# A change to a kernel

A Trainium2 kernel in raw Bass. Each change is traced through the code before it is run; then its result is given, and at the end why.

## The inputs

From the reference program:

~~~python
kernel_name = 'mk_decoder_postln_d2_seqx_r8_9ce74a'
~~~

The reference program's inputs, by name, type and shape:

~~~text
x: float32 [128, 64, 128]
ctx_1024: float32 [128, 64, 128]
itok_SxS2_0_2016: int32 [64, 64]
fside_BxSxS2_0: float32 [128, 64, 64]
mask_BxSxS2_ff0: float32 [128, 64, 64]
L0_attn_Wqkv_w: float32 [384, 128]
L0_attn_Wqkv_b: float32 [384]
L0_attn_conv_w: float32 [128, 128, 3]
L0_attn_conv_b: float32 [128]
L0_attn_out_w: float32 [128, 128]
L0_attn_out_b: float32 [128]
L0_xattn_igate_w: float32 [8, 384]
L0_xattn_igate_b: float32 [8]
L0_xattn_fgate_w: float32 [8, 384]
L0_xattn_fgate_b: float32 [8]
L0_xattn_rpe: float32 [2017, 128]
L0_xattn_ln_w: float32 [128]
L0_xattn_ln_b: float32 [128]
L0_ffn_ln1_g: float32 [128]
L0_ffn_ln1_b: float32 [128]
L0_ffn_Wqkv: float32 [128, 384]
L0_ffn_Wproj: float32 [128, 128]
L0_ffn_ln2_g: float32 [128]
L0_ffn_ln2_b: float32 [128]
L0_ffn_Wgate: float32 [128, 8]
L0_ffn_W1: float32 [8, 128, 512]
L0_ffn_b1: float32 [8, 512]
L0_ffn_W2: float32 [8, 512, 128]
L0_ffn_b2: float32 [8, 128]
L1_attn_wq: float32 [128, 128]
L1_attn_wk: float32 [128, 32]
L1_attn_wv: float32 [128, 32]
L1_attn_wo: float32 [128, 128]
L1_xattn_Wq: float32 [128, 128]
L1_xattn_bq: float32 [128]
L1_xattn_Wk: float32 [128, 128]
L1_xattn_bk: float32 [128]
L1_xattn_Wv: float32 [128, 128]
L1_xattn_bv: float32 [128]
L1_xattn_Wo: float32 [128, 128]
L1_xattn_bo: float32 [128]
L1_ffn_Wr: float32 [128, 16]
L1_ffn_br: float32 [16]
L1_ffn_W1: float32 [16, 128, 128]
L1_ffn_b1: float32 [16, 128]
L1_ffn_g1: float32 [16, 128]
L1_ffn_be1: float32 [16, 128]
L1_ffn_W2: float32 [16, 128, 128]
L1_ffn_b2: float32 [16, 128]
~~~

## The kernel

This version passes the check below. Parts that the changes do not touch are left out, as marked.

~~~python
from contextlib import ExitStack
from typing import NamedTuple
import numpy as np
import concourse.bass as bass
from concourse import mybir
F32 = mybir.dt.float32
BF16 = mybir.dt.bfloat16
I32 = mybir.dt.int32
U32 = mybir.dt.uint32
ACT = mybir.ActivationFunctionType
ALU = mybir.AluOpType
AX = mybir.AxisListType.X
P = 128
S = 64
D = 128
NB = P // S
H = 16
HD = D // H
MH = 8
MD = D // MH
NR = 2
V = 4
U = 2
CREDIT = 2
UN = 4
E0, F0 = 8, 4
E1 = 16
# ... lines 28 to 31 left out
SCALE = HD ** -0.5
# ... lines 33 to 62 left out
    at, out = 0, {}
# ... lines 64 to 67 left out
def build(nc, T, out):
    B = T["x"].shape[0]
    NT = B * S // P
# ... lines 71 to 73 left out
    with ExitStack() as ctx:
# ... lines 75 to 90 left out
        ident, ident16, causal16 = const("ident"), const16("ident16"), const16("causal16")
        scores_ps = ps("scores_ps", [P, U, NR, 512])
        turned_ps = ps("turned_ps", [P, 2, 512])
        heads_ps = ps("heads_ps", [P, 512])
        desk_ps = ps("desk_ps", [P, 512])
# ... lines 96 to 98 left out
        def both(name, n, dt=F32):
# ... lines 100 to 103 left out
        k_raw, q_ring = sb("k_raw", [P, P]), sb("q_ring", [P, U, P])
        x_T, q_T, o_T, ctx_o, y = both("x_T", P), both("q_T", P), both("o_T", P), both("ctx_o", D), both("y", D)
        turned, probs = both("turned", H * S), both("probs", H * S)
        k_bd, v_bd = both("k_bd", H // NR * P), both("v_bd", 8 * NB * 2 * (HD + 1))
        row_max, recip = both("row_max", H), both("recip", H)
# ... lines 109 to 128 left out
        k_ring = k_bd + [shared[:, 1024 * k:1024 * k + 1024] for k in range(2)]
# ... lines 130 to 134 left out
        c_in, c_two, hop_in = both("c_in", D), both("c_two", NB * D), both("hop_in", MH * S)
        c_T = both("c_T", P)
# ... lines 137 to 149 left out
        b_sum, xn, r4 = both("b_sum", D), both("xn", D), both("r4", D)
        h_T = both("h_T", P)
        rope_c, rope_s, rope_k = both("rope_c", 2 * P), both("rope_s", 2 * P), both("rope_k", P)
# ... lines 153 to 181 left out
        l_w = sb("l_w", [P, 6, D])
        c_w = sb("c_w", [P, 4, D])
        c_col, c_row = sb("c_col", [P, 4]), sb("c_row", [P, D])
        rt_w, rt_row = sb("rt_w", [P, E1]), sb("rt_row", [P, E1])
        got, got_at, got_w = both("got", 2 * D), both("got_at", 2, U32), both("got_w", 2)
        fm_in, fm = both("fm_in", 2 * S), both("fm", S)
        x5, x6 = both("x5", D), both("x6", D)
        x4, x5b = ([g_diag[u][:, D * k:D * k + D] for k in range(UN)] for u in range(U))
        x5_T, b_v = h_T, [a[:, 0:8 * NB * 2 * (HD + 1)] for a in decay]
        x6_T, b_q, b_k = ([hop_in[u][:, P * k:P * k + P] for u in range(U)] for k in range(3))
        part_sum, x4_raw, a_sum = h_mid, z, y
# ... lines 193 to 197 left out
        logits1 = sb("logits1", [P, NT, E1])
# ... lines 199 to 204 left out
        zeroed = sem("constants_set")
# ... lines 206 to 213 left out
        q1_copied, k_staged, v_copied = (sem(k) for k in ("q1_copied", "k_staged", "v_copied"))
# ... lines 215 to 225 left out
        c_loaded = [sem(f"c_loaded{u}") for u in range(U)]
# ... lines 227 to 237 left out
        got_loaded, x6_stored = ([sem(f"{k}{u}") for u in range(U)] for k in ("got_loaded", "x6_stored"))
# ... lines 239 to 253 left out
        class Signal(NamedTuple):
# ... lines 255 to 257 left out
            def of(self, n, k=None):
                k = self.per if k is None else k
                if isinstance(n, int) and not 0 <= n < NT:
                    return self.sem, self.start + (0 if n < 0 else self.per * NT)
                return self.sem, self.start + self.per * n + k
# ... lines 263 to 271 left out
        def attention(a, tiles, shift_start, shift_per):
            return Attention(Signal(sc_ready[a], tiles), Signal(sub_ready[a], shift_start, shift_per), Signal(exp_ready[a], 2 * tiles, 2),
                             Signal(tr_ready[a], 2 * tiles, 2), Signal(tr_copied[a], 2 * tiles, 2), Signal(pv_ready[a], tiles),
                             Signal(ctx_ready[a], 2 * tiles, 2), Signal(ct_ready[a], tiles))
        def first(name, per=1):
            return Signal(sem(name), 0, per)
        def again(signal, per=1):
            return Signal(signal.sem, signal.start + signal.per * NT, per)
        xc_turned, xc_copied, xb_added, gates_ready, gated, block_done, soft_done, csum_ready, g_spread, gm_ready = (
            first(k) for k in ("xc_turned", "xc_copied", "xb_added", "gates_ready", "gated", "block_done", "soft_done", "csum_ready",
                               "g_spread", "gm_ready"))
        m_spread, m_scored, m_v_ready, m_turned, m_copied, m_weighed = (
            first(k) for k in ("m_spread", "m_scored", "m_v_ready", "m_turned", "m_copied", "m_weighed"))
        m_shift, decayed, mixed, h_squared, m_rstd = (
            first("m_shift", 5), first("decayed", 2), first("mixed", 19), first("h_squared"), first("m_rstd", 4))
        xn_turned, xn_copied, f_roped, f_rotated, f_added, f_spread, f_values, f_v_copied = (
            first(k, 2 if k == "f_added" else 1) for k in ("xn_turned", "xn_copied", "f_roped", "f_rotated", "f_added", "f_spread",
                                                          "f_values", "f_v_copied"))
        f_o_copied, f_out, f_norm, f_rstd, r4_added, h_turned, h_copied, f_logits, f_logits_copied = (
            first(k, 5 if k == "f_norm" else 1) for k in ("f_o_copied", "f_out", "f_norm", "f_rstd", "r4_added", "h_turned", "h_copied",
                                                         "f_logits", "f_logits_copied"))
        a3 = attention(1, NT, 4 * NT, 4)
        x4_turned, x5_turned, x6_turned, c_turned = again(xc_turned), Signal(conv_ready, NT), again(gates_ready), again(csum_ready)
        x4_copied, x5_copied, x6_copied, c_copied = again(xc_copied), Signal(q2_copied, NT), again(m_v_ready), again(m_copied)
        a_roped, a_values, b_values = again(f_roped), Signal(val_ready, NT), again(f_values)
        a_v_copied, b_v_copied = Signal(v_copied, NT), again(f_v_copied)
        b_keys, b_k_copied, b_query, b_q_copied = again(m_scored), Signal(k_staged, NT), again(m_turned), Signal(q1_copied, NT)
        logits_ready, logits_copied = again(f_logits), again(f_logits_copied)
        out_ready = [again(m_weighed), again(f_out)]
        o_copied = [Signal(pad_copied, NT), Signal(oT_copied, NT)]
        norms = [again(mixed, 7), again(m_shift, 5), again(f_norm, 5)]
# ... lines 303 to 309 stand in the diff
        rows0, rows1 = dram("rows0", [NSLOT0, D]), dram("rows1", [NSLOT1, D])
        moe0, moe1 = dram("moe0", [NSLOT0, D]), dram("moe1", [NSLOT1, D])
        c_flat = T["ctx_1024"].rearrange("b s d -> (b s) d")
        x1 = dram("x1", [B * S, D])
# ... lines 314 to 353 left out
        def tile_rows(a, n):
            return a[bass.ds(n * P, P), :]
        W_READY = 5
        PUT_LOADS = 16 * NT // U // PUT
        X4_LOADS, SIDE_LOADS = RING + PUT_LOADS + 16 * NT, RING + PUT_LOADS + 24 * NT
        def live(n):
            return not isinstance(n, int) or 0 <= n < NT
        def after(eng, *signals):
            counts = [n if isinstance(n, int) else eng.to_reg(n) for _, n in signals]
            for (signal, _), n in zip(signals, counts):
                if not isinstance(n, int) or n > 0:
                    eng.wait_ge(signal, n)
# ... lines 366 to 389 left out
        def _(sp):
# ... lines 391 to 487 left out
            def load_slots(q, u):
                sp.wait_ge(s["e_turned"], q + 1)
                sp.dma_start(e_in[u], in0[bass.ds(q, 1)].rearrange("q p n -> p (q n)")).then_inc(e_in_loaded[u], 16)
            def store_slots(q, u):
                sp.wait_ge(s["e_out_done"], q + 3)
                sp.dma_start(out0[bass.ds(q, 1)].rearrange("q p n -> p (q n)"), e_out[u]).then_inc(e_stored[u], 16)
# ... lines 494 to 504 left out
            for u in range(U):
                sp.sem_inc(x6_stored[u], 16)
            fs_flat = T["fside_BxSxS2_0"].rearrange("b s t -> (b s) t")
            mask_flat = T["mask_BxSxS2_ff0"].rearrange("b s t -> (b s) t")
            def load_x4(n, u):
                after(sp, norms[0].of(n - 2, 2))
                sp.dma_start(x_in[u], tile_rows(r4_dram, n)).then_inc(in_loaded[u], 16)
            def load_side(n, u):
                after(sp, c_turned.of(n - 2), fm_added.of(n - 2))
                sp.dma_start(c_in[u], tile_rows(c_flat, n)).then_inc(c_loaded[u], 16)
                sp.dma_start(fm_in[u][:, 0:S], tile_rows(fs_flat, n)).then_inc(c_loaded[u], 16)
# ... lines 516 to 528 stand in the diff
            for u in range(U):
                sp.sem_inc(o_stored[u], 16)
                sp.sem_inc(z_stored[u], 16)
            load_puts(PAIRS // PUT, x6_dram)
            def load6(q, w):
                sp.wait_ge(s["o_turned"], q + 1)
                sp.dma_start(o_in[w].rearrange("p (i d) -> p i d", i=2),
                             rows1[bass.ds(q * 2 * P, 2 * P), :].rearrange("(i p) d -> p i d", p=P))\
# ... lines 537 to 550 left out
            def load7(t, u):
                sp.wait_ge(s["c1_done"], t + u + 1)
                sp.dma_start(x_in[u], tile_rows(x6_dram, t + u)).then_inc(z_loaded[u], 16)
            def store7(t, u):
                sp.wait_ge(s["ln_done"], LAST_LN + t + u + 3)
                sp.dma_start(tile_rows(out.rearrange("b s d -> (b s) d"), t + u), x_out[u]).then_inc(z_stored[u], 16)
# ... lines 557 to 568 left out
        def _(pe):
# ... lines 570 to 639 left out
            def period(i, j):
# ... lines 641 to 659 left out
                if live(i - 2):
                    pe.wait_ge(oT_copied, i - 1)
                    pe.matmul(heads_of[1][:, 256:384], o_T[1], a_w[:, 6, :], start=True, stop=True,
                              skip_group_check=True).then_inc(s["out_done"], 1)
# ... lines 664 to 683 left out
            with pe.Fori(0, S // U) as r:
                v = U * r
                for u in range(U):
                    pe.wait_ge(hx_loaded[u], 8 * v + 16)
                    pe.wait_ge(desk_empty, HOP_DESK + v + u + 1)
                    pe.transpose(desk_ps[:, 0:B], hx_in[u][0:B], ident[0:B, 0:B]).then_inc(desk_full, 1)
                    keep_busy(SPARE_HOPS)
                for u in range(U):
# ... lines 692 to 697 left out
                    for g in range(NR):
                        last = pe.matmul(scores_ps[0:B, u, g, 0:4 * S], hx_T[u][64 * g:64 * g + 64, 0:B],
                                         hop_bd[u][64 * g:64 * g + 64, :], start=True, stop=True,
                                         skip_group_check=True)
                    last.then_inc(s["hop_done"], 1)
# ... lines 703 to 721 stand in the diff
                after(pe, at.exped.of(n, g + 1))
                for k in range(4):
                    hp = 4 * g + k
                    last = pe.transpose(scores_ps[:, a, g, P * k:P * k + P], probs[a][:, P * hp:P * hp + P], ident)
                last.then_inc(at.turned.sem, 1)
            def weigh5(at, a, v):
                for hp in range(8):
                    for b in range(NB):
                        last = pe.matmul(heads_of[a][S * b:S * b + S, 18 * hp:18 * hp + 18],
                                         turned[a][:, P * hp + S * b:P * hp + S * b + S],
                                         v[:, 36 * hp + 18 * b:36 * hp + 18 * b + 18], start=True, stop=True,
                                         skip_group_check=True)
                last.then_inc(at.weighed.sem, 1)
            def turn_ctx5(at, a, n):
                after(pe, at.ctx.of(n))
                pe.transpose(heads_of[a][:, 384:512], ctx_o[a], ident).then_inc(at.ctx_turned.sem, 1)
            def values5(src_T, w, at):
                wv = w.rearrange("p (g h c) -> p h g c", g=8, h=2)
                for b in range(NB):
                    for par in range(2):
                        last = pe.matmul(desk_ps[S * par:S * par + S, at + S * b:at + S * b + S], src_T[:, S * b:S * b + S],
                                         wv[:, par], start=True, stop=True, skip_group_check=True)
                return last
            mix_ps = heads_of[0]
            def period(i, j):
# ... lines 747 to 764 left out
                if live(i - 1):
                    after(pe, mixed.of(i - 1), f_logits_copied.of(i - 5), f_v_copied.of(i - 2))
                    pe.transpose(desk_ps[:, 0:P], xn[1 - u], ident).then_inc(xn_turned.sem, 1)
                if live(i - 3):
                    turn_ctx5(a3, 1, i - 3)
                if live(i + 7):
# ... lines 771 to 773 left out
                    pe.transpose(mix_ps[:, P:2 * P], c_in[1 - u], ident).then_inc(xc_turned.sem, 1)
# ... lines 775 to 781 left out
                if live(i - 1):
                    after(pe, xn_copied.of(i - 1), m_shift.of(i + 1, 2), f_rotated.of(i - 2))
                    for k in range(4):
                        last = pe.matmul(heads_ps[:, P * k:P * k + P], f_w[:, k, :], h_T[1 - u], start=True, stop=True,
                                         skip_group_check=True)
                    last.then_inc(f_roped.sem, 1)
                    values5(h_T[1 - u], f_w[:, 4, :], 0).then_inc(f_values.sem, 1)
                if live(i + 7):
                    after(pe, xc_copied.of(i + 7))
                    for k, src in enumerate((xT_ring, cT_ring, cT_ring)):
                        last = pe.matmul(mix_ps[:, 0:16], src[(j + 7) % 8], g_w[:, k, :], start=(k == 0), stop=(k == 2),
                                         skip_group_check=True)
                    last.then_inc(gates_ready.sem, 1)
                if live(i - 4):
                    after(pe, f_norm.of(i - 4), f_v_copied.of(i - 1), f_logits_copied.of(i - 5))
                    pe.transpose(desk_ps[:, 0:P], x_out[u], ident).then_inc(h_turned.sem, 1)
# ... lines 798 to 800 left out
                if live(i + 1):
                    after(pe, m_shift.of(i + 1))
                    for k in range(4):
                        last = pe.transpose(scores_ps[:, 0, 0, P * k:P * k + P], probs[0][:, P * k:P * k + P], ident)
                    last.then_inc(m_turned.sem, 1)
                if live(i - 4):
                    after(pe, h_copied.of(i - 4))
# ... lines 808 to 815 stand in the diff
                    for g in range(4):
                        for b in range(NB):
                            at = g * 4 * (MD + 1) + b * 2 * (MD + 1)
                            last = pe.matmul(mix_ps[S * b:S * b + S, 2 * (MD + 1) * g:2 * (MD + 1) * (g + 1)],
                                             turned[0][:, P * g + S * b:P * g + S * b + S],
                                             m_vbd[1 - u][:, at:at + 2 * (MD + 1)], start=True, stop=True,
                                             skip_group_check=True)
# ... lines 823 to 835 left out
            with pe.Fori(0, E0 // 2) as r:
                for i in range(2 * GE):
# ... lines 838 to 850 left out
                    bank = (heads_ps, desk_ps)[u]
                    for f in range(F0):
                        pe.wait_ge(gelu_done, F0 * q + f + 1 + F0)
                        for j in range(J):
                            last = pe.matmul(bank[:, P * j:P * j + P], e_mid[u][:, f, P * j:P * j + P],
                                             e_w2[w][:, f, :], start=(f == 0 and j == 0),
                                             stop=(f == F0 - 1 and j == J - 1), skip_group_check=True)
# ... lines 858 to 861 left out
            def project5(a, n, w):
                after(pe, o_copied[a].of(n))
                pe.matmul(heads_of[a][:, 256:384], o_T[a], w, start=True, stop=True, skip_group_check=True)\
# ... lines 865 to 933 stand in the diff
            def experts_of(q):
                return [pe.value_load(expert_of[0:1, bass.ds(2 * q + i, 1)], min_val=0, max_val=E1 - 1) for i in range(2)]
            def cols(i):
# ... lines 937 to 942 left out
            def layer(q, w, bank, src, weights, biases, waits, done):
# ... lines 944 to 969 left out
        def _(act):
# ... lines 971 to 974 left out
            act.wait_ge(zeroed, U + 1)
# ... lines 976 to 1042 left out
            def exp5(at, a, n, g, scale):
                after(act, at.shift.of(n, at.shift.per // 2 * (g + 1)))
                half = probs[a][:, 512 * g:512 * g + 512]
                act.activation(half, half, ACT.Exp, scale=scale).then_inc(at.exped.sem, 1)
            def copy5(at, a, n, g):
                after(act, at.turned.of(n, g + 1))
                act.activation(turned[a][:, 512 * g:512 * g + 512], scores_ps[:, a, g, :], ACT.Identity)\
                   .then_inc(at.copied.sem, 1)
            def copy_values5(dst, at):
                vv = dst.rearrange("p (g b h c) -> p g b h c", g=8, b=NB, h=2)
                src = desk_ps[:, at:at + P].rearrange("p (b g c) -> p g b c", b=NB, g=8)
                for par in range(2):
                    rows = slice(S * par, S * par + S)
                    last = act.activation(vv[rows, :, :, par, 0:HD], src[rows], ACT.Identity)
                return last
            def period(i, j):
# ... lines 1059 to 1087 left out
                if live(i + 1):
# ... lines 1089 to 1091 left out
                    act.activation(floor[1 - u], cmax[1 - u], ACT.Exp, scale=-1.0).then_inc(decayed.sem, 1)
                if live(i - 1):
                    after(act, f_values.of(i - 1))
                    copy_values5(v_bd[1 - u], 0).then_inc(f_v_copied.sem, 1)
# ... lines 1096 to 1099 left out
                if j4 == 1 and live(i + 3):
# ... lines 1101 to 1103 left out
                    act.activation(soft4[:], exp_abs4[:], ACT.Ln, bias=1.0).then_inc(soft_done.sem, 2)
                if live(i + 1):
                    after(act, m_turned.of(i + 1), m_weighed.of(i))
                    act.activation(turned[0][:, 0:512], scores_ps[:, 0, 0, :], ACT.Identity).then_inc(m_copied.sem, 1)
# ... lines 1108 to 1117 left out
            with act.Fori(0, E0 // 2) as r:
                for i in range(2 * GE):
# ... lines 1120 to 1122 left out
                    for f in range(F0):
                        act.wait_ge(up_done, F0 * q + f + 1)
                        act.activation(e_mid[u][:, f, :], scores_ps[:, f // 2, f % 2, 0:GS], ACT.Gelu,
                                       bias=e_b1[w][:, f:f + 1]).then_inc(gelu_done, 1)
            act.wait_ge(late, 16 * len(late_loads))
            act.wait_ge(w_ready, W_READY + 2)
# ... lines 1129 to 1185 stand in the diff
            def period(i, j, live_pair):
                w = j % 2
                if live_pair(i):
                    experts = [act.value_load(expert_of[0:1, bass.ds(2 * i + k, 1)], min_val=0, max_val=E1 - 1)
                               for k in range(2)]
                    after(act, (s["o_down"], i + 1), (s["o_hturned"], i + 3))
                    for k, e in enumerate(experts):
                        cols = slice(P * k, P * k + P)
                        last = act.activation(o_g_T[w][:, cols], scores_ps[:, w, 1, cols], ACT.Gelu,
                                              scale=o_g[:, bass.ds(e, 1)], bias=o_b[:, bass.ds(e, 1)])
# ... lines 1196 to 1198 left out
        def _(dve):
# ... lines 1200 to 1288 left out
            def stats5(sig, at, k, n, u, src):
                after(dve, sig.of(n, at))
                dve.bn_stats(n_stat[:, k, u, :], src).then_inc(sig.sem, 1)
                after(dve, (w_turned, 1), sig.of(n, at + 1))
                dve.bn_aggr(n_mv[:, k, u, :], n_stat[:, k, u, :]).then_inc(sig.sem, 1)
                after(dve, sig.of(n, at + 2))
                dve.tensor_scalar(n_veps[:, k, u, :], n_mv[:, k, u, 1:2], EPS_LN, None, ALU.add).then_inc(sig.sem, 1)
            def apply5(sig, k, u, dst, src, *waits):
                after(dve, *waits)
                dve.tensor_scalar(dst, src, n_mv[:, k, u, 0:1], n_rstd[:, k, u, :], ALU.subtract, ALU.mult)\
                   .then_inc(sig.sem, 1)
            def divide5(at, a, n):
                after(dve, at.weighed.of(n))
                hv = heads_of[a][:, 0:144].rearrange("p (g c) -> p g c", g=H)
                dve.reciprocal(recip[a], hv[:, :, HD]).then_inc(at.ctx.sem, 1)
                after(dve, at.ctx.of(n, 1))
                dve.tensor_tensor(ctx_o[a].rearrange("p (g c) -> p g c", g=H), hv[:, :, 0:HD],
                                  recip[a].unsqueeze(2).broadcast_to([P, H, HD]), ALU.mult).then_inc(at.ctx.sem, 1)
            def shift5(at, a, n, g):
                sc = scores_ps[:, a, g, :].rearrange("p (h t) -> p h t", t=S)
                best = row_max[a][:, 8 * g:8 * g + 8]
                dve.tensor_reduce(best, sc, AX, ALU.max).then_inc(at.shift.sem, 1)
                after(dve, at.shift.of(n, 2 * g + 1))
                dve.tensor_tensor(probs[a][:, 512 * g:512 * g + 512].rearrange("p (h t) -> p h t", t=S), sc,
                                  best.unsqueeze(2).broadcast_to([P, 8, S]), ALU.subtract).then_inc(at.shift.sem, 1)
            def rope5(sig, u):
                qk = heads_ps[:].rearrange("p (g r n) -> p r g n", g=2, n=P)
                for k, (dst, table) in enumerate(((rope_c, "cos"), (rope_s, "sin"))):
                    last = dve.tensor_tensor(dst[u].rearrange("p (g n) -> p g n", g=2), qk[:, k],
                                             const(table).unsqueeze(1).broadcast_to([P, 2, P]), ALU.mult)
                last.then_inc(sig.sem, 1)
# ... lines 1320 to 1541 left out
            def combine(n, u, rows, count, loads, dst):
                dve.wait_ge(count, loads)
                dve.wait_ge(s["weights_got"], n + 2)
                dve.scalar_tensor_tensor(y[u], rows[:, 0:D], got_w[u][:, 0:1], x_in[u], ALU.mult, ALU.add)\
                   .then_inc(s["c1_done"], 1)
                dve.wait_ge(s["c1_done"], n + 2)
                dve.scalar_tensor_tensor(dst[u], rows[:, D:2 * D], got_w[u][:, 1:2], y[u], ALU.mult, ALU.add)\
                   .then_inc(s["c2_done"], 1)
# ... lines 1550 to 1565 stand in the diff
                dve.scalar_tensor_tensor(part_sum[u], got[u][:, 0:D], got_w[u][:, 0:1], x_in[u], ALU.mult, ALU.add)\
                   .then_inc(norms[0].sem, 1)
                after(dve, norms[0].of(n, 2))
                dve.scalar_tensor_tensor(x4_raw[u], got[u][:, D:2 * D], got_w[u][:, 1:2], part_sum[u], ALU.mult, ALU.add)\
# ... lines 1570 to 1608 stand in the diff
            route(2, E1, logits1, False)
            dve.sem_inc(routed, 1)
            def cols(i):
                return slice(P * i, P * i + P)
            def period(i, j, live_pair):
# ... lines 1614 to 1617 left out
                if live_pair(i - 2):
                    after(dve, (s["o_down"], i + 1), (o_stored[w], 8 * (i - 2 - w) + 16))
                    dve.tensor_copy(o_out[w], (heads_ps, desk_ps)[w][:, 0:2 * P]).then_inc(s["o_out_done"], 1)
# ... lines 1621 to 1656 left out
        def _(pool):
# ... lines 1658 to 1698 left out
            def rstd5(sig, k, u):
                pool.tensor_tensor(n_rstd[:, k, u, :], n_veps[:, k, u, :], minus_half[:, 0:1], ALU.pow).then_inc(sig.sem, 1)
            def spread5(dst, src, table):
                heads = dst.shape[1] // P
                return pool.tensor_tensor(dst.rearrange("p (h t) -> p h t", t=P), src.unsqueeze(1).broadcast_to([P, heads, P]),
                                          const(table).unsqueeze(2).broadcast_to([P, heads, P]), ALU.mult)
# ... lines 1705 to 1723 left out
                    spread5(k_ring[2 + 1 - u], rope_k[1 - u], "head16").then_inc(f_spread.sem, 1)
# ... lines 1725 to 1777 left out
            last.then_inc(zeroed, 1)
            pool.wait_ge(zeroed, U + 2)
            for u in range(U):
                pool.wait_ge(e_stored[u], 16 * GE * E0 // 2 + 16)
            def get5(n, u):
                after(pool, norms[0].of(n - 2, 3))
                pool.tensor_copy(got_at[u], slot_get[:, :, bass.ds(n, 1)].rearrange("p k t -> p (k t)"))\
                    .then_inc(s["got_ready"], 1)
                after(pool, (routed, 1), (s["got_ready"], CREDIT + n + 1))
                for k in range(2):
                    pool.indirect_dma_start(out=got[u][:, D * k:D * k + D], out_offset=None, in_=moe0,
                                            in_offset=bass.IndirectOffsetOnAxis(ap=got_at[u][:, k:k + 1], axis=0))\
# ... lines 1790 to 1821 stand in the diff
            def period(i, j, live_pair):
                w = j % 2
                if live_pair(i + 1):
# ... lines 1825 to 1865 left out
~~~

## The check

Each version is built for the chip and then run in the instruction-level simulator with its race detector on. The run must end, and the outputs must be finite and agree with the reference within bounds. A version can fail by a data race, a semaphore race, a deadlock, NaN or inf, wrong values, a read of memory that it has not written, or a refusal by the build. The simulator fills memory that was never written with NaN and refuses most reads of bytes that still belong to an earlier tile. The race detector takes semaphore waits and drains, with what follows from them, as order. Queue order serves between TensorE's matmuls and transposes, except in the row-tile case below; on another engine it does not order a compute instruction's write after an earlier compute instruction's read, whatever the distance. It also counts as data races, when nothing orders them, two engines on one PSUM bank and 32-partition quadrant, reads included; two matmuls from different row tiles of one tiling mode into one bank and quadrant; and two Pool instructions in which different Q7 cores both read or both write the same 16 partitions, the cores being counted from each operand's start partition. A wait on an engine's compute instruction covers its earlier compute instructions. Most reads of SBUF or PSUM bytes last written under another tensor's name are refused, padding included.

## Change 1, to the kernel above

~~~diff
--- before.py
+++ after.py
@@ -303,7 +303,7 @@
         norm_rstd = [again(m_rstd), again(f_rstd), again(r4_added)]
         rotated, rope_added, a_spread, b_spread = again(f_rotated), again(f_added, 2), again(m_spread), again(f_spread)
         fm_added, x5b_added = again(g_spread), again(xb_added)
-        a5 = [attention(0, NT, 4 * NT, 4), attention(1, 2 * NT, 8 * NT, 6)]
+        a5 = [attention(0, NT, 4 * NT, 4), attention(1, 2 * NT, 8 * NT, 4)]
         hop_dram = dram("hop_dram", [B * S, MH * S])
         xn_dram, r4_dram = dram("xn_dram", [B * S, D]), dram("r4_dram", [B * S, D])
         x6_dram = dram("x6_dram", [B * S, D])
@@ -516,13 +516,13 @@
                 sp.dma_start(fm_in[u][:, S:2 * S], tile_rows(mask_flat, n)).then_inc(c_loaded[u], 16)
             def period(i, j):
                 u = j % U
-                if live(i - 4):
-                    after(sp, norms[2].of(i - 4))
-                    sp.dma_start(tile_rows(x6_dram, i - 4), x6[u]).then_inc(x6_stored[u], 16)
                 if live(i + 4):
                     load_x4(i + 4, u)
-                if live(i):
-                    load_side(i, u)
+                if live(i + 2):
+                    load_side(i + 2, u)
+                if live(i - 2):
+                    after(sp, norms[2].of(i - 2))
+                    sp.dma_start(tile_rows(x6_dram, i - 2), x6[u]).then_inc(x6_stored[u], 16)
             periods(sp, period, -4)
             for u in range(U):
                 sp.wait_ge(x6_stored[u], 16 * (NT // U) + 16)
@@ -703,19 +703,21 @@
             pe.wait_ge(desk_empty, HOP_DESK + S + 1)
             pe.wait_ge(s["hop_out0"], S + CREDIT)
             pe.wait_ge(s["hop_out1"], S + CREDIT)
-            def masks(a, bank):
-                pe.matmul(bank, ident16, causal16.unsqueeze(1).broadcast_to([P, 8, S]), start=True, stop=False,
-                          skip_group_check=True)
-            def scores5(at, a, q, keys, causal):
-                if causal:
-                    for g in range(NR):
-                        masks(a, scores_ps[:, a, g, :])
+            def causal5(a):
+                for g in range(NR):
+                    pe.matmul(scores_ps[:, a, g, :], ident16, causal16.unsqueeze(1).broadcast_to([P, 8, S]),
+                              start=True, stop=False, skip_group_check=True)
+            def bias5(a, bias):
+                for g in range(NR):
+                    pe.matmul(scores_ps[:, a, g, :], ident, bias.unsqueeze(1).broadcast_to([P, 8, S]),
+                              start=True, stop=False, skip_group_check=True)
+            def scores5(at, a, q, keys):
                 by_pair = keys.rearrange("p (h t) -> p h t", t=P)
                 for g in range(NR):
                     rows = slice(64 * g, 64 * g + 64)
                     for b in range(NB):
                         last = pe.matmul(scores_ps[S * b:S * b + S, a, g, :], q[rows, S * b:S * b + S],
-                                         by_pair[rows, :, S * b:S * b + S], start=not causal, stop=True,
+                                         by_pair[rows, :, S * b:S * b + S], start=False, stop=True,
                                          skip_group_check=True)
                 last.then_inc(at.score.sem, 1)
             def turn5(at, a, n, g):
@@ -808,8 +810,10 @@
                     pe.matmul(desk_ps[:, 0:8], x_T[u], f_gate[:], start=True, stop=True, skip_group_check=True)\
                       .then_inc(f_logits.sem, 1)
                 if live(i - 1):
-                    after(pe, f_spread.of(i - 1), a3.copied.of(i - 2))
-                    scores5(a3, 1, q_ring[:, 1 - u, :], k_ring[2 + 1 - u], True)
+                    after(pe, a3.copied.of(i - 2))
+                    causal5(1)
+                    after(pe, f_spread.of(i - 1))
+                    scores5(a3, 1, q_ring[:, 1 - u, :], k_ring[2 + 1 - u])
                 if live(i + 1):
                     after(pe, m_copied.of(i + 1), m_v_ready.of(i + 1), gated.of(i + 7), block_done.of(i + 5) if j4 == 2 else gated.of(i + 7),
                           mixed.of(i, 5))
@@ -865,69 +869,75 @@
                   .then_inc(out_ready[a].sem, 1)
             def period(i, j):
                 u = j % U
-                if live(i - 3):
-                    after(pe, a5[1].copied.of(i - 3), norms[2].of(i - 4, 1), b_v_copied.of(i - 3))
+                if live(i):
+                    after(pe, norms[1].of(i), a_v_copied.of(i + 2), b_v_copied.of(i))
+                    pe.transpose(desk_ps[:, 0:P], x5[u], ident).then_inc(x5_turned.sem, 1)
+                if live(i - 1):
+                    after(pe, a5[1].copied.of(i - 1), norms[2].of(i - 2, 1), b_v_copied.of(i - 1))
                     weigh5(a5[1], 1, b_v[1 - u])
-                if live(i - 1):
-                    project5(0, i - 1, l_w[:, 5, :])
+                if live(i):
+                    after(pe, x5_copied.of(i))
+                    pe.matmul(desk_ps[:, 0:P], c_w[:, 0, :], x5_T[u], start=True, stop=True, skip_group_check=True)\
+                      .then_inc(b_query.sem, 1)
+                    after(pe, fm_added.of(i), a5[1].copied.of(i - 1))
+                    bias5(1, fm[u])
+                if live(i + 1):
+                    turn5(a5[0], 0, i + 1, 0)
+                if live(i):
+                    after(pe, (zeroed, U + 1), b_q_copied.of(i), b_spread.of(i))
+                    scores5(a5[1], 1, b_q[u], k_ring[2 + u])
+                if live(i - 1):
+                    turn_ctx5(a5[1], 1, i - 1)
+                if live(i + 1):
+                    turn5(a5[0], 0, i + 1, 1)
+                if live(i - 2):
+                    after(pe, norms[2].of(i - 2), b_q_copied.of(i))
+                    pe.transpose(desk_ps[:, 0:P], x6[u], ident).then_inc(x6_turned.sem, 1)
+                if live(i + 1):
+                    after(pe, (c_loaded[1 - u], SIDE_LOADS + 24 * (i + 1 - (1 - u)) + 48), b_q_copied.of(i), a_v_copied.of(i + 2), b_v_copied.of(i))
+                    pe.transpose(desk_ps[:, P:2 * P], c_in[1 - u], ident).then_inc(c_turned.sem, 1)
+                if live(i - 1):
+                    project5(1, i - 1, c_w[:, 3, :])
+                if live(i + 1):
+                    after(pe, a5[0].copied.of(i + 1), norms[1].of(i, 1), a_v_copied.of(i + 1))
+                    weigh5(a5[0], 0, v_bd[1 - u])
+                if live(i + 3):
+                    after(pe, norms[0].of(i + 3), rotated.of(i + 2))
+                    pe.transpose(heads_ps[:, 0:P], x4[(j + 3) % UN], ident).then_inc(x4_turned.sem, 1)
+                if live(i - 2):
+                    after(pe, x6_copied.of(i - 2), c_copied.of(i + 1))
+                    pe.matmul(desk_ps[:, 0:E1], x6_T[u], rt_w[:], start=True, stop=True, skip_group_check=True)\
+                      .then_inc(logits_ready.sem, 1)
+                if live(i + 1):
+                    after(pe, c_copied.of(i + 1), x6_copied.of(i - 2))
+                    pe.matmul(desk_ps[:, P:2 * P], c_w[:, 1, :], c_T[1 - u], start=True, stop=True, skip_group_check=True)\
+                      .then_inc(b_keys.sem, 1)
+                if live(i):
+                    turn5(a5[1], 1, i, 0)
                 if live(i + 2):
-                    after(pe, norms[0].of(i + 2), rotated.of(i + 1))
-                    pe.transpose(heads_ps[:, 0:P], x4[(j + 2) % UN], ident).then_inc(x4_turned.sem, 1)
-                if live(i - 2):
-                    after(pe, (zeroed, U + 1), b_q_copied.of(i - 2), b_spread.of(i - 2), a5[1].copied.of(i - 3))
-                    scores5(a5[1], 1, b_q[u], k_ring[2 + u], False)
-                if live(i - 4):
-                    after(pe, norms[2].of(i - 4), a_v_copied.of(i + 1), b_q_copied.of(i - 2), logits_copied.of(i - 5))
-                    pe.transpose(desk_ps[:, 0:P], x6[u], ident).then_inc(x6_turned.sem, 1)
-                if live(i - 1):
-                    after(pe, (c_loaded[1 - u], SIDE_LOADS + 24 * (i - 1 - (1 - u)) + 48), a_v_copied.of(i + 1), b_q_copied.of(i - 2))
-                    pe.transpose(desk_ps[:, P:2 * P], c_in[1 - u], ident).then_inc(c_turned.sem, 1)
-                if live(i):
-                    turn5(a5[0], 0, i, 0)
-                    turn5(a5[0], 0, i, 1)
-                if live(i - 3):
-                    turn_ctx5(a5[1], 1, i - 3)
+                    after(pe, a5[0].copied.of(i + 1))
+                    causal5(0)
+                if live(i + 1):
+                    turn_ctx5(a5[0], 0, i + 1)
                 if live(i + 2):
-                    after(pe, x4_copied.of(i + 2))
+                    after(pe, a_spread.of(i + 2))
+                    scores5(a5[0], 0, q_ring[:, u, :], k_ring[u])
+                if live(i + 3):
+                    after(pe, x4_copied.of(i + 3))
                     for k in range(4):
-                        last = pe.matmul(heads_ps[:, P * k:P * k + P], l_w[:, k, :], x_T[u], start=True, stop=True,
+                        last = pe.matmul(heads_ps[:, P * k:P * k + P], l_w[:, k, :], x_T[1 - u], start=True, stop=True,
                                          skip_group_check=True)
                     last.then_inc(a_roped.sem, 1)
-                if live(i - 4):
-                    after(pe, x6_copied.of(i - 4), c_copied.of(i - 1))
-                    pe.matmul(desk_ps[:, 0:E1], x6_T[u], rt_w[:], start=True, stop=True, skip_group_check=True)\
-                      .then_inc(logits_ready.sem, 1)
-                if live(i - 1):
-                    after(pe, c_copied.of(i - 1), x6_copied.of(i - 4))
-                    pe.matmul(desk_ps[:, P:2 * P], c_w[:, 1, :], c_T[1 - u], start=True, stop=True, skip_group_check=True)\
-                      .then_inc(b_keys.sem, 1)
-                if live(i):
-                    after(pe, a5[0].copied.of(i), norms[1].of(i - 1, 1), a_v_copied.of(i))
-                    weigh5(a5[0], 0, v_bd[u])
-                if live(i - 3):
-                    project5(1, i - 3, c_w[:, 3, :])
-                if live(i + 2):
-                    after(pe, logits_copied.of(i - 4), b_k_copied.of(i - 1), a_v_copied.of(i + 1))
-                    values5(x_T[u], l_w[:, 4, :], 0).then_inc(a_values.sem, 1)
-                if live(i - 1):
-                    after(pe, logits_copied.of(i - 4), b_k_copied.of(i - 1))
+                if live(i + 1):
+                    project5(0, i + 1, l_w[:, 5, :])
+                if live(i):
+                    turn5(a5[1], 1, i, 1)
+                if live(i + 3):
+                    after(pe, logits_copied.of(i - 2), b_k_copied.of(i + 1))
+                    values5(x_T[1 - u], l_w[:, 4, :], 0).then_inc(a_values.sem, 1)
+                if live(i + 1):
+                    after(pe, logits_copied.of(i - 2), b_k_copied.of(i + 1))
                     values5(c_T[1 - u], c_w[:, 2, :], P).then_inc(b_values.sem, 1)
-                if live(i - 2):
-                    turn5(a5[1], 1, i - 2, 0)
-                if live(i + 1):
-                    after(pe, a_spread.of(i + 1), a5[0].copied.of(i))
-                    scores5(a5[0], 0, q_ring[:, 1 - u, :], k_ring[1 - u], True)
-                if live(i - 2):
-                    turn5(a5[1], 1, i - 2, 1)
-                if live(i - 1):
-                    after(pe, norms[1].of(i - 1), a_v_copied.of(i + 2), b_v_copied.of(i - 1))
-                    pe.transpose(desk_ps[:, 0:P], x5[1 - u], ident).then_inc(x5_turned.sem, 1)
-                if live(i):
-                    turn_ctx5(a5[0], 0, i)
-                if live(i - 1):
-                    after(pe, x5_copied.of(i - 1))
-                    pe.matmul(desk_ps[:, 0:P], c_w[:, 0, :], x5_T[1 - u], start=True, stop=True, skip_group_check=True)\
-                      .then_inc(b_query.sem, 1)
             periods(pe, period, -4)
             count(2, E1)
             pe.wait_ge(counts_read, 2)
@@ -1129,57 +1139,57 @@
             act.wait_ge(zeroed, U + 2)
             def period(i, j):
                 u = j % U
-                if live(i + 2):
-                    after(act, x4_turned.of(i + 2))
-                    act.activation(x_T[u], heads_ps[:, 0:P], ACT.Identity).then_inc(x4_copied.sem, 1)
-                if live(i - 4):
-                    after(act, x6_turned.of(i - 4), c_turned.of(i - 1))
-                    act.activation(x6_T[u], desk_ps[:, 0:P], ACT.Identity).then_inc(x6_copied.sem, 1)
-                if live(i - 1):
-                    after(act, c_turned.of(i - 1))
-                    act.activation(c_T[1 - u], desk_ps[:, P:2 * P], ACT.Identity).then_inc(c_copied.sem, 1)
-                if live(i):
-                    copy5(a5[0], 0, i, 0)
-                    copy5(a5[0], 0, i, 1)
-                if live(i - 3):
-                    after(act, a5[1].ctx_turned.of(i - 3))
+                if live(i):
+                    after(act, x5_turned.of(i))
+                    act.activation(x5_T[u], desk_ps[:, 0:P], ACT.Identity).then_inc(x5_copied.sem, 1)
+                if live(i + 1):
+                    exp5(a5[0], 0, i + 1, 0, SCALE)
+                if live(i):
+                    after(act, b_query.of(i))
+                    act.activation(b_q[u], desk_ps[:, 0:P], ACT.Identity, bias=c_col[:, 2:3], scale=SCALE)\
+                       .then_inc(b_q_copied.sem, 1)
+                if live(i + 1):
+                    exp5(a5[0], 0, i + 1, 1, SCALE)
+                    copy5(a5[0], 0, i + 1, 0)
+                if live(i - 1):
+                    after(act, a5[1].ctx_turned.of(i - 1))
                     act.activation(o_T[1], heads_of[1][:, 384:512], ACT.Identity, bias=c_col[:, 3:4])\
                        .then_inc(o_copied[1].sem, 1)
-                if live(i - 4):
-                    after(act, logits_ready.of(i - 4), b_keys.of(i - 1))
-                    act.activation(logits1[:, bass.ds(i - 4, 1), :].rearrange("p t e -> p (t e)"), desk_ps[:, 0:E1], ACT.Identity)\
+                if live(i + 1):
+                    copy5(a5[0], 0, i + 1, 1)
+                if live(i - 2):
+                    after(act, x6_turned.of(i - 2), c_turned.of(i + 1))
+                    act.activation(x6_T[u], desk_ps[:, 0:P], ACT.Identity).then_inc(x6_copied.sem, 1)
+                if live(i + 1):
+                    after(act, c_turned.of(i + 1))
+                    act.activation(c_T[1 - u], desk_ps[:, P:2 * P], ACT.Identity).then_inc(c_copied.sem, 1)
+                if live(i):
+                    exp5(a5[1], 1, i, 0, 1.0)
+                if live(i + 3):
+                    after(act, x4_turned.of(i + 3))
+                    act.activation(x_T[1 - u], heads_ps[:, 0:P], ACT.Identity).then_inc(x4_copied.sem, 1)
+                if live(i - 2):
+                    after(act, logits_ready.of(i - 2), b_keys.of(i + 1))
+                    act.activation(logits1[:, bass.ds(i - 2, 1), :].rearrange("p t e -> p (t e)"), desk_ps[:, 0:E1], ACT.Identity)\
                        .then_inc(logits_copied.sem, 1)
-                if live(i - 1):
-                    after(act, b_keys.of(i - 1), b_spread.of(i - 3))
+                if live(i + 1):
+                    after(act, b_keys.of(i + 1), b_spread.of(i - 1))
                     act.activation(b_k[1 - u], desk_ps[:, P:2 * P], ACT.Identity, bias=c_col[:, 1:2])\
                        .then_inc(b_k_copied.sem, 1)
-                if live(i - 2):
-                    exp5(a5[1], 1, i - 2, 0, 1.0)
-                if live(i + 2):
-                    after(act, a_values.of(i + 2), b_values.of(i - 1))
-                    copy_values5(v_bd[u], 0).then_inc(a_v_copied.sem, 1)
-                if live(i - 2):
-                    exp5(a5[1], 1, i - 2, 1, 1.0)
-                if live(i - 1):
-                    after(act, b_values.of(i - 1))
+                if live(i):
+                    copy5(a5[1], 1, i, 0)
+                if live(i + 1):
+                    after(act, a5[0].ctx_turned.of(i + 1))
+                    act.activation(o_T[0], heads_of[0][:, 384:512], ACT.Identity).then_inc(o_copied[0].sem, 1)
+                if live(i):
+                    exp5(a5[1], 1, i, 1, 1.0)
+                    copy5(a5[1], 1, i, 1)
+                if live(i + 3):
+                    after(act, a_values.of(i + 3), b_values.of(i + 1))
+                    copy_values5(v_bd[1 - u], 0).then_inc(a_v_copied.sem, 1)
+                if live(i + 1):
+                    after(act, b_values.of(i + 1))
                     copy_values5(b_v[1 - u], P).then_inc(b_v_copied.sem, 1)
-                if live(i - 2):
-                    copy5(a5[1], 1, i - 2, 0)
-                    copy5(a5[1], 1, i - 2, 1)
-                if live(i - 1):
-                    after(act, x5_turned.of(i - 1))
-                    act.activation(x5_T[1 - u], desk_ps[:, 0:P], ACT.Identity).then_inc(x5_copied.sem, 1)
-                if live(i):
-                    after(act, a5[0].ctx_turned.of(i))
-                    act.activation(o_T[0], heads_of[0][:, 384:512], ACT.Identity).then_inc(o_copied[0].sem, 1)
-                if live(i + 1):
-                    exp5(a5[0], 0, i + 1, 0, SCALE)
-                if live(i - 1):
-                    after(act, b_query.of(i - 1))
-                    act.activation(b_q[1 - u], desk_ps[:, 0:P], ACT.Identity, bias=c_col[:, 2:3], scale=SCALE)\
-                       .then_inc(b_q_copied.sem, 1)
-                if live(i + 1):
-                    exp5(a5[0], 0, i + 1, 1, SCALE)
             periods(act, period, -4)
             route_exponentials(2, E1)
             act.wait_ge(routed, 2)
@@ -1550,16 +1560,6 @@
             def get_weights(n, tile, u):
                 dve.tensor_copy(got_w[u], weight[:, :, bass.ds(tile, 1)].rearrange("p k t -> p (k t)"))\
                    .then_inc(s["weights_got"], 1)
-            def bias_and_shift5(n, u, g):
-                biased = probs[1][:, 512 * g:512 * g + 512].rearrange("p (h t) -> p h t", t=S)
-                best = row_max[1][:, 8 * g:8 * g + 8]
-                dve.tensor_tensor(biased, scores_ps[:, 1, g, :].rearrange("p (h t) -> p h t", t=S),
-                                  fm[u].unsqueeze(1).broadcast_to([P, 8, S]), ALU.add).then_inc(a5[1].shift.sem, 1)
-                after(dve, a5[1].shift.of(n, 3 * g + 1))
-                dve.tensor_reduce(best, biased, AX, ALU.max).then_inc(a5[1].shift.sem, 1)
-                after(dve, a5[1].shift.of(n, 3 * g + 2))
-                dve.tensor_tensor(biased, biased, best.unsqueeze(2).broadcast_to([P, 8, S]), ALU.subtract)\
-                   .then_inc(a5[1].shift.sem, 1)
             def combine5(n, u):
                 dve.tensor_copy(got_w[u], weight[:, :, bass.ds(n, 1)].rearrange("p k t -> p (k t)")).then_inc(norms[0].sem, 1)
                 after(dve, norms[0].of(n, 1), (in_loaded[u], X4_LOADS + 8 * (n - u) + 16), (got_loaded[u], 16 * (n - u) + 32))
@@ -1570,39 +1570,41 @@
                    .then_inc(norms[0].sem, 1)
             def period(i, j):
                 u = j % U
-                if live(i + 2):
-                    apply5(norms[0], 0, u, x4[(j + 2) % UN], x4_raw[u], norm_rstd[0].of(i + 2), x4_turned.of(i - 2))
-                if live(i - 4):
-                    apply5(norms[2], 2, u, x6[u], b_sum[u], norm_rstd[2].of(i - 4), (x6_stored[u], 8 * (i - 4 - u) + 16), x6_turned.of(i - 6))
-                if live(i - 3):
-                    divide5(a5[1], 1, i - 3)
-                if live(i - 1):
-                    after(dve, out_ready[0].of(i - 1))
-                    dve.tensor_tensor(a_sum[1 - u], heads_of[0][:, 256:384], x4[(j - 1) % UN], ALU.add).then_inc(norms[1].sem, 1)
-                    stats5(norms[1], 1, 1, i - 1, 1 - u, a_sum[1 - u])
-                if live(i - 2):
-                    after(dve, a5[1].score.of(i - 2), fm_added.of(i - 2))
-                    bias_and_shift5(i - 2, u, 0)
-                if live(i - 1):
-                    apply5(norms[1], 1, 1 - u, x5[1 - u], a_sum[1 - u], norm_rstd[1].of(i - 1), x5_turned.of(i - 3), x5b_added.of(i - 3))
-                if live(i - 2):
-                    bias_and_shift5(i - 2, u, 1)
-                if live(i):
-                    divide5(a5[0], 0, i)
-                if live(i + 2):
-                    after(dve, a_roped.of(i + 2), rope_added.of(i))
-                    rope5(rotated, u)
-                if live(i - 3):
-                    after(dve, out_ready[1].of(i - 3), x5b_added.of(i - 3))
-                    dve.tensor_tensor(b_sum[1 - u], heads_of[1][:, 256:384], x5b[(j - 3) % UN], ALU.add).then_inc(norms[2].sem, 1)
-                    stats5(norms[2], 1, 2, i - 3, 1 - u, b_sum[1 - u])
+                if live(i + 1):
+                    after(dve, a5[0].score.of(i + 1))
+                    shift5(a5[0], 0, i + 1, 0)
+                if live(i - 1):
+                    divide5(a5[1], 1, i - 1)
+                if live(i + 1):
+                    shift5(a5[0], 0, i + 1, 1)
                 if live(i + 3):
                     combine5(i + 3, 1 - u)
                     stats5(norms[0], 3, 0, i + 3, 1 - u, x4_raw[1 - u])
-                if live(i + 1):
-                    after(dve, a5[0].score.of(i + 1))
-                    shift5(a5[0], 0, i + 1, 0)
-                    shift5(a5[0], 0, i + 1, 1)
+                if live(i):
+                    after(dve, a5[1].score.of(i))
+                    shift5(a5[1], 1, i, 0)
+                if live(i - 1):
+                    after(dve, out_ready[1].of(i - 1), x5b_added.of(i - 1))
+                    dve.tensor_tensor(b_sum[1 - u], heads_of[1][:, 256:384], x5b[(j - 1) % UN], ALU.add).then_inc(norms[2].sem, 1)
+                    stats5(norms[2], 1, 2, i - 1, 1 - u, b_sum[1 - u])
+                if live(i + 3):
+                    apply5(norms[0], 0, 1 - u, x4[(j + 3) % UN], x4_raw[1 - u], norm_rstd[0].of(i + 3), x4_turned.of(i - 1))
+                if live(i + 1):
+                    divide5(a5[0], 0, i + 1)
+                if live(i):
+                    shift5(a5[1], 1, i, 1)
+                if live(i - 1):
+                    apply5(norms[2], 2, 1 - u, x6[1 - u], b_sum[1 - u], norm_rstd[2].of(i - 1),
+                           (x6_stored[1 - u], 8 * (i - 1 - (1 - u)) + 16), x6_turned.of(i - 3))
+                if live(i + 1):
+                    after(dve, out_ready[0].of(i + 1))
+                    dve.tensor_tensor(a_sum[1 - u], heads_of[0][:, 256:384], x4[(j + 1) % UN], ALU.add).then_inc(norms[1].sem, 1)
+                    stats5(norms[1], 1, 1, i + 1, 1 - u, a_sum[1 - u])
+                if live(i + 3):
+                    after(dve, a_roped.of(i + 3), rope_added.of(i + 1))
+                    rope5(rotated, 1 - u)
+                if live(i + 1):
+                    apply5(norms[1], 1, 1 - u, x5[1 - u], a_sum[1 - u], norm_rstd[1].of(i + 1), x5_turned.of(i - 1), x5b_added.of(i - 1))
             periods(dve, period, -4)
             dve.wait_ge(*logits_copied.of(NT - 1))
             link(dve.tensor_tensor(logits1[:], logits1[:], rt_row[:].unsqueeze(1).broadcast_to([P, NT, E1]), ALU.add))
@@ -1790,32 +1792,33 @@
                         .then_inc(got_loaded[u], 16)
             def period(i, j):
                 u = j % U
-                if live(i - 1):
-                    after(pool, (c_loaded[1 - u], SIDE_LOADS + 24 * (i - 1 - (1 - u)) + 48), a5[1].shift.of(i - 3))
+                if live(i + 1):
+                    after(pool, (c_loaded[1 - u], SIDE_LOADS + 24 * (i + 1 - (1 - u)) + 48), a5[1].score.of(i - 1))
                     pool.tensor_tensor(fm[1 - u], fm_in[1 - u][:, 0:S], fm_in[1 - u][:, S:2 * S], ALU.add)\
                         .then_inc(fm_added.sem, 1)
-                    after(pool, norms[1].of(i - 1, norms[1].per - 1))
-                    rstd5(norm_rstd[1], 1, 1 - u)
-                if live(i + 4):
-                    get5(i + 4, u)
-                if live(i - 1):
-                    after(pool, norms[1].of(i - 1), norms[2].of(i - 5, 1))
-                    pool.tensor_tensor(x5b[(j - 1) % UN], x5[1 - u], c_row[:], ALU.add).then_inc(x5b_added.sem, 1)
-                    after(pool, b_k_copied.of(i - 1), a5[1].score.of(i - 3))
-                    spread5(k_ring[2 + 1 - u], b_k[1 - u], "head16").then_inc(b_spread.sem, 1)
-                if live(i + 2):
-                    after(pool, rotated.of(i + 2), a5[0].score.of(i))
-                    pool.tensor_tensor(q_ring[:, u, :], rope_c[u][:, 0:P], rope_s[u][:, 0:P], ALU.add).then_inc(rope_added.sem, 1)
-                    pool.tensor_tensor(rope_k[u], rope_c[u][:, P:2 * P], rope_s[u][:, P:2 * P], ALU.add).then_inc(rope_added.sem, 1)
-                if live(i - 3):
-                    after(pool, norms[2].of(i - 3, norms[2].per - 1))
-                    rstd5(norm_rstd[2], 2, 1 - u)
-                if live(i + 2):
-                    after(pool, rope_added.of(i + 2))
-                    spread5(k_ring[u], rope_k[u], "head16").then_inc(a_spread.sem, 1)
                 if live(i + 3):
                     after(pool, norms[0].of(i + 3, norms[0].per - 1))
                     rstd5(norm_rstd[0], 0, 1 - u)
+                if live(i + 4):
+                    get5(i + 4, u)
+                if live(i - 1):
+                    after(pool, norms[2].of(i - 1, norms[2].per - 1))
+                    rstd5(norm_rstd[2], 2, 1 - u)
+                if live(i + 1):
+                    after(pool, b_k_copied.of(i + 1), a5[1].score.of(i - 1))
+                    spread5(k_ring[2 + 1 - u], b_k[1 - u], "head16").then_inc(b_spread.sem, 1)
+                    after(pool, norms[1].of(i + 1, norms[1].per - 1))
+                    rstd5(norm_rstd[1], 1, 1 - u)
+                if live(i + 3):
+                    after(pool, rotated.of(i + 3), a5[0].score.of(i + 1))
+                    pool.tensor_tensor(q_ring[:, 1 - u, :], rope_c[1 - u][:, 0:P], rope_s[1 - u][:, 0:P], ALU.add).then_inc(rope_added.sem, 1)
+                    pool.tensor_tensor(rope_k[1 - u], rope_c[1 - u][:, P:2 * P], rope_s[1 - u][:, P:2 * P], ALU.add).then_inc(rope_added.sem, 1)
+                if live(i + 1):
+                    after(pool, norms[1].of(i + 1), norms[2].of(i - 3, 1))
+                    pool.tensor_tensor(x5b[(j + 1) % UN], x5[1 - u], c_row[:], ALU.add).then_inc(x5b_added.sem, 1)
+                if live(i + 3):
+                    after(pool, rope_added.of(i + 3))
+                    spread5(k_ring[1 - u], rope_k[1 - u], "head16").then_inc(a_spread.sem, 1)
             periods(pool, period, -4)
             pool.wait_ge(routed, 2)
             put([RING + PUT_LOADS + 24 * NT] * 2 + [RING + PUT_LOADS + 48 * NT] * 2, rows1, NSLOT1)
~~~

### Trace

1. The hunks, in order.
- a5[1]: shift signals per tile go from 6 to 4.
- SP: side loads move to i+2 and the x6 store to i-2.
- PE helpers: `causal5` and `bias5` open the `scores_ps` banks with start=True. `scores5` then always accumulates.
- a3: `causal5(1)` moves ahead of the `f_spread` wait.
- PE period: reordered with new offsets over `desk_ps`, `heads_ps`, `heads_of`, `scores_ps`.
- ACT period: reordered to match.
- DVE: `bias_and_shift5` is deleted in favour of `shift5`, and the period is reordered.
- Pool: the period is reordered.

2. Does the count of 4 agree with its producers? `shift5` increments twice per g, so 4 per tile. `exp5` waits for `per // 2 * (g + 1)`, giving 2 and 4. `after(dve, at.shift.of(n, 2 * g + 1))` gives 1 and 3. These agree.

3. Is `bias5` sound? It computes ident.T @ fm broadcast over 8 heads, so out[p, h*64+t] = fm[p, t], the sum that the deleted vector add made. Both operands are F32, and 8*64 = 512 columns fill one bank. start=True sets the bits over all four quadrants, and `scores5` adds with start=False. Bank g receives only row tile 64g besides the full-height matmul, as in the causal path of a3. The values of the mask input are not printed; an infinite one would make 0*inf, but that is not shown. No printed line refutes the change.

4. Is `fm` reused safely? Pool writes fm for n after `a5[1].score.of(n-2)`. The PE reads fm of n-2 in `bias5` before that score, so the wait covers the read. The overwritten `scores_ps[:, 1]` is covered by `a5[1].copied.of(i - 1)`.

5. a3 hunk: `causal5(1)` runs after `a3.copied.of(i - 2)`, the last read of those banks. Only the key operand needs `f_spread`, if left-out Pool lines order `q_ring` apart from it, and that wait precedes `scores5`.

6. Is there a cycle in a middle trip i?
- PE x5(i) needs DVE's last apply of trip i-1 and ACT's last copies of trip i-1.
- `turn5(a5[0], i+1, 0)` needs exp5, which needs DVE's first shift, which needs score(i+1) from PE trip i-1.
- `scores5(a5[1], i)` needs b_q of this trip, and b_spread from Pool trip i-1.
- x4_turned(i+3) needs DVE's apply, which stands after shift(a5[1], i, 0) and out_ready[1](i-1). Both come earlier on the PE. Pool's rstd0 waits only for score(i-1) and DVE statistics.
- project5(0, i+1) needs o_copied[0], which stands after copy5(a5[1], i, 0), fed by the turn5 before it.
- Pool's rotated(i+3) needs rope5, fed by a_roped, which stands before project5(0) on the PE. a_spread(i+2) dates from trip i-1.
No cycle appears.

7. First trips on `desk_ps`. Trip -3 writes a_values(0), and ACT copies it. At trip -2 a_values(1) waits only for logits_copied and b_k_copied, both at their starting counts, and neither x5 nor c is live. Can it overwrite desk under ACT's copy of tile 0? Earlier in that trip the PE waits on `x4_copied.of(i + 2 + 1)`, that is tile 1. ACT issues that after the tile-0 value copy, and a wait on an engine's compute instruction covers its earlier compute instructions. Ordered. At trip -1, c_turned(0) waits for a_v_copied(1).

8. Middle trips on `desk_ps`. x5(i) waits for a_v_copied(i+2) and b_v_copied(i), the last desk reads of trip i-1. x6_turned waits for b_q_copied(i). The x6 copy waits for c_turned, the logits matmul for c_copied, the logits copy for b_keys, and both values matmuls for logits_copied and b_k_copied. All reads are fenced while x5, c and values are live.

9. Last trips on `desk_ps`. The old x6 transpose waited on `logits_copied.of(i - 5)`, the logits of the tile before it. The new one waits only on `norms[2].of(i - 2), b_q_copied.of(i)`. What replaces that wait when other work has ended?
- Trip NT: x6_turned(NT-2). The prior desk read is logits_copied(NT-3) in ACT trip NT-1. ACT then issues copy5(a5[1], NT-1), which `weigh5` of NT-1 waits for on the PE. Ordered.
- Trip NT, later: the logits matmul for NT-2 writes `desk_ps[:, 0:E1]`, and ACT reads it into logits1[NT-2]. No values, turn5 or c work is live after it.
- Trip NT+1: `live(i - 2)` holds for tile NT-1. x5, `weigh5`, b_query, bias5, scores, turn5 and turn_ctx5 are not live. The PE's next instruction is the transpose of x6 of NT-1 into `desk_ps[:, 0:P]`, the same bank and columns.

10. Can its two waits imply the logits copy? b_q_copied.of(NT+1) is the total, last met by ACT in trip NT-1, before that copy. norms[2].of(NT-1) comes from DVE in trip NT. DVE's chain is out_ready[1](NT-1), the sum, the statistics, Pool's rstd2, then apply with x6_stored and x6_turned(NT-3). out_ready[1] is the PE's project5(1, NT-1), issued before the logits matmul and fed by o_copied[1], which ACT issues before the logits copy. Pool and SP wait on no logits signal there. DVE's `logits_copied.of(NT - 1)` wait comes after its periods. Nothing orders ACT's read of logits NT-2 before the PE's overwrite.

11. Queue order joins only the PE matmul to the PE transpose; the read is on ACT. The Trainium skill's PSUM page says that a TensorE write and a ScalarE access to one bank and quadrant at once collide, so even disjoint columns would count. Whether `periods` peels through NT+1 is in left-out lines. The old kernel needed trips to NT+3 for its i-4 work, so tile NT-1 must be processed.

12. Remaining places. x5b has four slots and waits for norms[2](i-3, 1). v_bd of n+2 is written after a_values(n+2), issued after weigh5 of n. The k_ring writes wait for score(n-2). heads_ps rewrites wait for rotated(i+2). SP side loads wait for c_turned(n-2) and fm_added(n-2). These close.

13. Forecast: the build and the run should find no cycle, and steady trips look fenced. The drain at trip NT+1 leaves the ACT read of logits NT-2 and the PE transpose of x6 NT-1 unordered on one bank, a data race on every schedule by the detector's order.

Verdict before the run: it fails with a data race (chance of passing: 8 in 100).

### Result

The version failed with a data race.

~~~text
PsumBankConflict: PSUM bank conflict (core 0): PE WRITE(desk_ps) and the earlier Activation READ(desk_ps) both use PSUM bank 7, partitions 0-31, and nothing orders them: the earlier instruction is Activation instruction #3807 and engine PE is only synchronized with Activation instructions through #3806.
Prior Instruction I-11546 : ACT Activation wait:S[m_scored]>=128 out=[dt.float32@logits1_set+992:[[1024, 128], [1, 16]]] in=[dt.float32@desk_ps_set:[[512, 128], [1, 16]], 0, 1, 0] func=ActivationFunctionType.Identity  update:S[f_logits_copied]++1
Current Instruction I-7761 :  PE Matmult wait:S[q1_copied]>=128 out=[dt.float32@desk_ps_set:[[512, 128], [1, 128]]] in=[dt.float32@consts_set:[[1016, 128], [1, 128]], dt.float32@x6_set+128:[[256, 128], [1, 128]]] start_tensor_calc=True stop_tensor_calc=True is_transpose=True tile_size=(128, 128) tile_position=(0, 0)  update:S[gates_ready]++1
~~~

## Trying a fix

Steps 9 and 10 found this. `logits1_set+992` is 62*16, tile NT-2 with NT = 64; `x6_set+128` is the slot of tile 63; `q1_copied>=128` is the spent `b_q_copied`. The transpose needs `logits_copied.of(i - 3)`, the renumbered old wait; the other `desk_ps` writes hold theirs.

~~~diff
--- before.py
+++ after.py
@@ -892,5 +892,5 @@
                     turn5(a5[0], 0, i + 1, 1)
                 if live(i - 2):
-                    after(pe, norms[2].of(i - 2), b_q_copied.of(i))
+                    after(pe, norms[2].of(i - 2), b_q_copied.of(i), logits_copied.of(i - 3))
                     pe.transpose(desk_ps[:, 0:P], x6[u], ident).then_inc(x6_turned.sem, 1)
                 if live(i + 1):
~~~

At trip NT+1 the PE now waits for Activation's read of tile NT-2 before it transposes tile NT-1. No cycle follows: that read belongs to the previous trip and needs only `logits_ready` and `b_keys`, both issued by the PE by then. For tile -1 the count is the signal's start. What remains is a fault that the race hid, such as the values of the mask in the `bias5` matmul or another unfenced drain trip; neither is visible in the printed lines. Chance of passing: 86 in 100.

The patched version passed the check.

The run confirms that waiting for the previous tile's logits copy removes the conflict, and that no deadlock or mask fault lay behind it; it was not run on a chip. The patch cures the fault. In steady trips `b_q_copied.of(i)` already implied the wait, so it gives up no overlap there. The forecast's "needs only `logits_ready` and `b_keys`" omits the Activation instructions queued ahead, which are fed without this transpose. No other printed write of `desk_ps` lacks such an order.

## Why change 1 failed

The rule is the check's: two engines on one bank and 32-partition quadrant need an order, reads included. Before the change `logits_copied.of(i - 5)` gave it in every trip. In steady trips `b_q_copied.of(i)` stood in for it; in the drain no new query copy comes.

A chip is exposed too: the Trainium skill's PSUM page says that colliding accesses raise `PSUM_COLLISION` and spoil reads. Whether the two overlap in time was not run.

The trace in hindsight. Steps 9 and 10 decided it: the drain trip NT+1 and the two waits that cannot imply the logits copy. Step 10's timing recounts: the query copies reach their total in trip 63, and `norms[2]` for the last tile comes in trip 64.

Step 6 is false in "waits only for score(i-1) and DVE statistics": Pool's period first also waits for `c_loaded[1 - u]`, the loads of tile i+1, which SP issues a trip earlier. No cycle follows, and the patched version ran to its end.

Step 5's "Only the key operand needs `f_spread`" rests on left-out Pool lines for `q_ring`. Step 11's doubt whether `periods` reaches NT+1 is settled: the failing instruction is from that trip. Step 3's doubt about the mask is settled for the check's inputs by the pass.

To carry over. When tiles move within a software pipeline and a wait on a shared PSUM bank's reader is replaced by a later signal, rerun the drain trips: a signal whose producer has reached its final count no longer orders the reads issued after it.
